# A change to a kernel

A Trainium2 kernel in raw Bass. Each change is traced through the code before it is run; then its result is given, and at the end why.

## The inputs

From the reference program:

~~~python
kernel_name = 'mk_adaln_d2_jaxref_r8_25f4c0'
~~~

The reference program's inputs, by name, type and shape:

~~~text
L0_attn_x: float32 [4, 512, 256]
L0_attn_wq: float32 [256, 256]
L0_attn_bq: float32 [256]
L0_attn_wk: float32 [256, 256]
L0_attn_bk: float32 [256]
L0_attn_wv: float32 [256, 256]
L0_attn_bv: float32 [256]
L0_attn_wo: float32 [256, 256]
L0_attn_bo: float32 [256]
L0_ffn_gate_w: float32 [256, 8]
L0_ffn_w_gate: float32 [8, 256, 176]
L0_ffn_w_up: float32 [8, 256, 176]
L0_ffn_w_down: float32 [8, 176, 256]
L0_ffn_sw_gate: float32 [256, 352]
L0_ffn_sw_up: float32 [256, 352]
L0_ffn_sw_down: float32 [352, 256]
L0_c: float32 [4, 256]
L0_wmod: float32 [256, 1536]
L1_attn_w_q: float32 [256, 2048]
L1_attn_w_kv: float32 [256, 1024]
L1_attn_w_dense: float32 [2048, 256]
L1_ffn_gate_w: float32 [32, 256]
L1_ffn_w1: float32 [32, 128, 256]
L1_ffn_w2: float32 [32, 256, 128]
L1_ffn_w3: float32 [32, 128, 256]
L1_ffn_sw1: float32 [256, 256]
L1_ffn_sw2: float32 [256, 256]
L1_ffn_sw3: float32 [256, 256]
L1_c: float32 [4, 256]
L1_wmod: float32 [256, 1536]
~~~

## The kernel

This version passes the check below. Parts that the changes do not touch are left out, as marked.

~~~python
from contextlib import ExitStack
import numpy as np
import concourse.bass as bass
from concourse import mybir
ALU = mybir.AluOpType
ACT = mybir.ActivationFunctionType
AX = mybir.AxisListType
F32 = mybir.dt.float32
F32R = mybir.dt.float32r
I32 = mybir.dt.int32
U32 = mybir.dt.uint32
P = 128
B, S, D = 4, 512, 256
KT = D // P
TT = S // P
NT = B * TT
LN_EPS = 1e-5
BIG = 3.0e38
H0, HD0 = 16, 16
GROUP0 = 4
HALF0 = H0 // 4
# ... lines 22 to 34 left out
        self.sem, self.n = sem, 0
    def up(self, by=1):
        self.n += by
        return self.sem, self.n
class Banks:
    def __init__(self, first, n):
        self.first, self.n, self.turn = first, n, 0
        self.free = {first + i: None for i in range(n)}
        self.had = {}
    def next(self):
        for _ in range(self.n):
            bank = self.first + self.turn % self.n
            self.turn += 1
            if bank not in self.had or self.free[bank] is not self.had[bank]:
                self.had[bank] = self.free[bank]
                return bank
        raise AssertionError("no bank is free at this step")
class Kernel:
    def __init__(self, nc, ins, out, stack):
        self.nc, self.ins, self.out, self.stack = nc, ins, out, stack
        self.pe, self.dve, self.act, self.pool, self.sp = nc.tensor, nc.vector, nc.scalar, nc.gpsimd, nc.sync
        self.psum = stack.enter_context(nc.psum_tensor("psum", [P, 8, 512], F32))
# ... lines 57 to 59 left out
        self.ident = self.sb(stack, "ident", [P, P])
        self.mod = [self.sb(stack, f"mod{l}", [P, 12, B]) for l in range(2)]
# ... lines 62 to 72 left out
        self.stacks = nc.dram_tensor("stacks", (B, 2, 2, 6, P // 2, S), F32).ap()
# ... lines 74 to 79 left out
    def sb(self, stack, name, shape, dtype=F32):
        return stack.enter_context(self.nc.sbuf_tensor(name, shape, dtype))
    def sem(self, name):
        if name not in self.counts:
            self.counts[name] = Count(self.stack.enter_context(self.nc.semaphore(name)))
        return self.counts[name]
# ... lines 86 to 96 left out
def begin(k):
    sp, act, pool, ins = k.sp, k.act, k.pool, k.ins
    x_in = ins["x"].rearrange("b (t p) d -> p (b t) d", p=P)
    first, ident = k.sem("dma_x0"), k.sem("dma_ident")
    act.dma_start(k.x[:, 0:TT, :], x_in[:, 0:TT, :]).then_inc(first.sem, 16)
    x0 = first.up(16)
    act.dma_start(k.ident[:, :], ins["ident"]).then_inc(ident.sem, 16)
# ... lines 104 to 114 left out
def load_rest_of_x(k):
    sp, rest = k.sp, k.sem("dma_x")
# ... lines 117 to 139 left out
def modulation(k, l, w, bank, bank_free):
    pe, dve, act = k.pe, k.dve, k.act
    c, sc, mod = k.c, k.silu_c, k.mod[l]
# ... lines 143 to 178 left out
class Norm:
    def __init__(self, k, stack, tag, l, which, n_split, n_32, n_xn=2):
        self.k, self.l, self.which, self.n_split, self.n_32 = k, l, which, n_split, n_32
        self.xn = k.sb(stack, f"xn_{tag}", [P, n_xn, D])
        self.h32 = k.sb(stack, f"h32_{tag}", [P, n_32, KT, S])
# ... lines 184 to 187 left out
        self.s_xn, self.s_xT, self.s_h = k.sem("dve_xn"), k.sem("pe_xT"), k.sem("dve_h")
        self.s_hi, self.s_lo = k.sem("act_h_hi"), k.sem("pool_h_lo")
        self.xn_free = [None] * n_xn
        self.turned, self.h_ready, self.split_ready = {}, {}, {}
        self.banks = {}
        self.split_free = [None] * max(n_split, 1)
        self.n_xn, self.xn_of = 0, {}
    def vector_stats(self, tiles, lo=0):
# ... lines 196 to 207 left out
        self.at = slice(lo, lo + len(tiles))
        self.stats = s.sem, s.n
    def scalar_sd(self):
        k, act = self.k, self.k.act
        act.wait_ge(*k.eps_ready)
        act.wait_ge(*self.stats)
        act.activation(k.lnw[:, 0, self.at], k.mv[:, self.at, 1], ACT.Sqrt,
                       bias=k.eps[:, 0:1]).then_inc(self.s_sd.sem, 1)
        self.sd = self.s_sd.up()
    def vector_rstd(self):
# ... lines 218 to 223 left out
        dve.scalar_tensor_tensor(a, var, LN_EPS, r, ALU.add, ALU.mult).then_inc(s.sem, 1)
        dve.wait_ge(*s.up())
        dve.tensor_tensor(c, a, r, ALU.mult).then_inc(s.sem, 1)
        dve.wait_ge(*s.up())
        dve.tensor_scalar(a, c, -0.5, 1.5, ALU.mult, ALU.add).then_inc(s.sem, 1)
        dve.wait_ge(*s.up())
        dve.tensor_tensor(rstd, a, r, ALU.mult).then_inc(s.sem, 1)
        dve.wait_ge(*s.up())
    def vector_xn(self, b, t, at):
        k, dve, n = self.k, self.k.dve, self.n_xn % len(self.xn_free)
        self.n_xn += 1
        if self.xn_free[n]:
            dve.wait_ge(*self.xn_free[n])
        dve.tensor_scalar(self.xn[:, n, :], k.x[:, b * TT + t, :], k.mv[:, at, 0:1], k.lnw[:, 4, at:at + 1],
                          ALU.subtract, ALU.mult).then_inc(self.s_xn.sem, 1)
        self.xn_of[b, t] = n, self.s_xn.up()
    def tensor_turn(self, b, t, banks):
        k, pe = self.k, self.k.pe
        if t == 0:
            self.banks[b] = [banks.next() for _ in range(KT)]
            for bank in self.banks[b]:
                if banks.free[bank]:
                    pe.wait_ge(*banks.free[bank])
        n, ready = self.xn_of[b, t]
        pe.wait_ge(*ready)
        for i in range(KT):
            mm = pe.transpose(k.psum[:, self.banks[b][i], t * P:(t + 1) * P], self.xn[:, n, i * P:(i + 1) * P],
                              k.ident[:, :])
        mm.then_inc(self.s_xT.sem, 1)
        self.xn_free[n] = self.turned[b] = self.s_xT.up()
    def vector_h(self, b, banks, free=None):
        k, dve, j, mod, s = self.k, self.k.dve, 3 * self.which, self.k.mod[self.l], self.s_h
        if free:
            dve.wait_ge(*free)
        dve.wait_ge(*k.mod_ready[self.l])
        dve.wait_ge(*self.turned[b])
        for i in range(KT):
            dve.tensor_scalar(self.h32[:, b % self.n_32, i, :], k.psum[:, self.banks[b][i], :],
                              mod[:, 2 * (j + 1) + i, b:b + 1], mod[:, 2 * j + i, b:b + 1],
                              ALU.mult, ALU.add).then_inc(s.sem, 1)
            banks.free[self.banks[b][i]] = self.h_ready[b, i] = s.up()
    def scalar_h(self, b, banks):
        k, act, j, mod, s = self.k, self.k.act, 3 * self.which, self.k.mod[self.l], self.k.sem("act_h")
        act.wait_ge(*k.mod_ready[self.l])
        act.wait_ge(*self.turned[b])
        for i in range(KT):
            act.activation(self.h32[:, b % self.n_32, i, :], k.psum[:, self.banks[b][i], :], ACT.Identity,
                           bias=mod[:, 2 * j + i, b:b + 1],
                           scale=mod[:, 2 * (j + 1) + i, b:b + 1]).then_inc(s.sem, 1)
            banks.free[self.banks[b][i]] = self.h_ready[b, i] = s.up()
    def scalar_hi(self, b):
        k, act, slot = self.k, self.k.act, b % self.n_split
        if self.split_free[slot]:
            act.wait_ge(*self.split_free[slot])
        for i in range(KT):
            act.wait_ge(*self.h_ready[b, i])
            act.activation(self.hh[:, slot, i, :], self.h32[:, b % self.n_32, i, :],
                           ACT.Copy).then_inc(self.s_hi.sem, 1)
            self.h_ready[b, i, "hi"] = self.s_hi.up()
    def gpsimd_lo(self, b):
        k, pool, slot = self.k, self.k.pool, b % self.n_split
        for i in range(KT):
            pool.wait_ge(*self.h_ready[b, i, "hi"])
            pool.tensor_tensor(self.hl[:, slot, i, :], self.h32[:, b % self.n_32, i, :], self.hh[:, slot, i, :],
                               ALU.subtract).then_inc(self.s_lo.sem, 1)
            self.split_ready[b] = self.s_lo.up()
    def split(self, b, i, cols=slice(0, S)):
        return self.hh[:, b % self.n_split, i, cols], self.hl[:, b % self.n_split, i, cols]
def tensor_residual(k, yT, half, bank, ready):
    pe, done = k.pe, k.sem("pe_yT")
    pe.wait_ge(*ready)
    for t in range(TT // 2):
        tile = half * (TT // 2) + t
        for i in range(KT):
            mm = pe.transpose(k.psum[:, bank, t * D + i * P:t * D + (i + 1) * P], yT[:, i, tile * P:(tile + 1) * P],
                              k.ident[:, :])
    mm.then_inc(done.sem, 1)
    return done.up()
def vector_residual(k, b, half, bank, ready):
    dve, done = k.dve, k.sem("dve_x")
    lo = b * TT + half * (TT // 2)
    xs = k.x[:, lo:lo + TT // 2, :].rearrange("p t d -> p (t d)")
    dve.wait_ge(*ready)
    dve.tensor_tensor(xs, xs, k.psum[:, bank, :], ALU.add).then_inc(done.sem, 1)
# ... lines 308 to 311 left out
def attention0(k):
    ins, psum = k.ins, k.psum
    pe, dve, act, pool, sp = k.pe, k.dve, k.act, k.pool, k.sp
    with ExitStack() as st:
        sb = lambda name, shape, dt=F32: k.sb(st, "a0_" + name, shape, dt)
        NH, NET, NW = 3, 3, 3 * D
        wo_hi, wo_lo = sb("wo_hi", [P, GROUP0 * D], F32R), sb("wo_lo", [P, GROUP0 * D], F32R)
# ... lines 319 to 337 stand in the diff
        s_small, s_const = k.sem("dma_small"), k.sem("pool_a0_const")
        s_whi, s_wlo, s_ident = k.sem("act_w_hi"), k.sem("pool_w_lo"), k.sem("act_ident")
        s_qk, s_v, s_vc, s_ropeE, s_ropeO = k.sem("pe_qk"), k.sem("pe_v"), k.sem("act_v"), k.sem("dve_rope"), k.sem("act_rope")
        s_turned, s_qkhi, s_qklo = k.sem("pool_rope"), k.sem("act_qk_hi"), k.sem("pool_qk_lo")
        s_to, s_stk = [k.sem(f"dma_qk{i}") for i in range(2)], [k.sem(f"dma_stk{i}") for i in range(NH)]
        s_s, s_max, s_ncol, s_nT, s_nrow = k.sem("pe_s"), k.sem("dve_max"), k.sem("pool_ncol"), k.sem("pe_nT"), k.sem("act_nrow")
        s_nmax = [k.sem(f"dma_nmax{i}") for i in range(2)]
        s_sT, s_e, s_pv = k.sem("pe_sT"), k.sem("act_e"), k.sem("pe_pv")
        s_cT, s_rinv, s_ctxn, s_ctx = k.sem("dve_cT"), k.sem("dve_rinv"), k.sem("pool_ctx"), k.sem("dve_ctx")
# ... lines 347 to 358 stand in the diff
        def w(i, a, z):
            return w_hi[:, i * NW + a:i * NW + z], w_lo[:, i * NW + a:i * NW + z]
        def sync_stage(j):
            src, hi, lo, c = staged[j]
            one = k.sem(f"dma_stage{j}")
            sp.dma_start(stage(j), src[:, c * S:(c + 1) * S]).then_inc(one.sem, 16)
            stage_in[j] = one.up(16)
        def scalar_stage(j):
            src, hi, lo, c = staged[j]
            act.wait_ge(*stage_in[j])
            act.activation(hi[:, c * S:(c + 1) * S], stage(j), ACT.Copy).then_inc(s_whi.sem, 1)
            stage_in[j, "hi"] = s_whi.up()
        def gpsimd_stage(j):
            src, hi, lo, c = staged[j]
            pool.wait_ge(*stage_in[j, "hi"])
            pool.tensor_tensor(lo[:, c * S:(c + 1) * S], stage(j), hi[:, c * S:(c + 1) * S],
                               ALU.subtract).then_inc(s_wlo.sem, 1)
            stage_in[j, "lo"] = s_wlo.up()
# ... lines 377 to 382 left out
        wmod_read, g.free[first] = modulation(k, 0, wmod, first, None)
        for j in range(len(staged)):
            sync_stage(j)
        sp.dma_start(rope[:, :, :], ins["rope"]).then_inc(s_small.sem, 16)
        s_small.up(16)
        sp.dma_start(bias[:, :], ins["b0_qk"]).then_inc(s_small.sem, 16)
# ... lines 389 to 404 left out
        pool.tensor_scalar(bias[:, 1:2], bias[:, 1:2], HD0 ** -0.5, None, ALU.mult).then_inc(s_const.sem, 1)
        bias_ready = s_const.up()
        act.wait_ge(*k.ident_ready)
        act.activation(ident_r[:, :], k.ident[:, :], ACT.Copy).then_inc(s_ident.sem, 1)
        ident_r_ready = s_ident.up()
        for j in range(n_w):
            scalar_stage(j)
            gpsimd_stage(j)
        w_ready = stage_in[n_w - 1, "lo"]
        pe.wait_ge(*k.ident_ready)
        def tensor_bias():
            bank = g.next()
            pe.wait_ge(*small)
            for j in (n_w, n_w + 1):
                pe.wait_ge(*stage_in[j])
            if g.free[bank]:
                pe.wait_ge(*g.free[bank])
            for m in range(KT):
                for gr in range(GROUP0):
                    c = (gr % 2) * D + m * P
                    mm = pe.matmul(psum[:, bank, m:m + 1], stage(n_w + gr // 2)[:, c:c + P], bvp[:, gr:gr + 1],
                                   start=(gr == 0), stop=(gr == GROUP0 - 1))
            mm.then_inc(s_o.sem, 1)
            return bank, s_o.up()
        def vector_bias(bank, ready):
# ... lines 430 to 437 stand in the diff
            if g.free[n]:
                pe.wait_ge(*g.free[n])
            pe.wait_ge(*norm.split_ready[b])
            if (b, i, odd) == (0, 0, 0):
                pe.wait_ge(*w_ready)
            col = (2 * i + odd) * P
            for kt in range(KT):
                mm = k.mm3(psum[:, n, :], w(kt, col, col + P), norm.split(b, kt), kt == 0, kt == KT - 1)
            mm.then_inc(s_qk.sem, 1)
# ... lines 447 to 493 stand in the diff
                for block in blocks:
                    for hh in range(2):
                        sp.dma_start(k.stacks[b, i, hh, block],
                                     qk[64 * hh:64 * hh + 64, i, x, :].bitcast(F32)).then_inc(s_to[i].sem, 16)
                        written[b, i] = qk_free[i] = s_to[i].up(16)
        def tensor_v(b, pair):
# ... lines 500 to 505 stand in the diff
                    mm = k.mm3(psum[:, n, j * D:(j + 1) * D], norm.split(b, kt, slice(t * P, (t + 1) * P)),
# ... lines 507 to 533 stand in the diff
        def tensor_scores(G, r):
            p, qt = divmod(r, TT)
            u = 8 * G + r
            n = 2 * (u % 2)
            if u >= 2:
# ... lines 539 to 545 stand in the diff
            for hh in range(2):
                rows = slice(64 * hh, 64 * hh + 48)
                mm = pe.matmul(psum[:, n + hh, :], pair[rows, 0, qt * P:(qt + 1) * P], pair[rows, 1, :], start=True,
                               stop=True)
            mm.then_inc(s_s.sem, 1)
            s_done[u] = s_s.up()
        def vector_max(G, r):
            p, qt = divmod(r, TT)
# ... lines 554 to 561 left out
        def gpsimd_ncol(G):
            pairs = ncol[:, G % 2, :, 0:2 * GROUP0].rearrange("p t (h x) -> p t h x", x=2)
# ... lines 564 to 571 left out
            pool.tensor_tensor(lo, nmax[:, G % 2], hi, ALU.subtract).then_inc(s_ncol.sem, 1)
            ncol_ready[G] = s_ncol.up()
        def tensor_nT(G):
            nT_bank[G] = n = late.next()
            if late.free[n]:
                pe.wait_ge(*late.free[n])
# ... lines 578 to 585 left out
        def scalar_nrow(G):
# ... lines 587 to 589 left out
            act.activation(nrow[:, G % 2, :], psum[0:8, nT_bank[G], :], ACT.Copy).then_inc(s_nrow.sem, 1)
            late.free[nT_bank[G]] = nrow_ready[G] = s_nrow.up()
        def gpsimd_nmax(G):
            pool.wait_ge(*nrow_ready[G])
            for p in range(2):
                pair = of(G, p)
                for hh in range(2):
                    row = 2 * (2 * p + hh)
# ... lines 598 to 611 stand in the diff
                pe.wait_ge(*ones_in)
            pair, rows = of(G, p), slice(64 * hh, 64 * hh + 50)
            pe.matmul(psum[:, 4 + hh, :], pair[rows, 1, kt * P:(kt + 1) * P], pair[rows, 0, :], start=True,
                      stop=True).then_inc(s_sT.sem, 1)
            sT_done[u] = s_sT.up()
            if G % 2 and r == 7:
                stk_free[G // 2] = sT_done[u]
        def scalar_exp(G, r, hh):
            kt, p = divmod(r, 2)
# ... lines 621 to 627 stand in the diff
            act.activation(et[:, n % NET, 2 * p + hh, :], psum[:, 4 + hh, :], ACT.Exp).then_inc(s_e.sem, 1)
            e_done[u] = s_e.up()
        def tensor_pv(G, kt):
            b, gr = divmod(G, H0 // GROUP0)
            n = TT * G + kt
            if kt == 0:
# ... lines 634 to 644 stand in the diff
            pv_done[n] = s_pv.up()
        cT_done, rinv_done, ctxn_done, ctx_done, ctxhi_done, ctx_ready = ({} for _ in range(6))
        ctx_free = [None] * GROUP0
        blocks = cT[:, :].rearrange("p (c i) -> p c i", i=32)
# ... lines 649 to 657 stand in the diff
            dve.wait_ge(*cT_done[G])
            if G:
                dve.wait_ge(*ctxn_done[G - 1])
            dve.reciprocal(rinv[:, :, :], blocks[:, :, HD0:HD0 + 1]).then_inc(s_rinv.sem, 1)
            rinv_done[G] = s_rinv.up()
        def gpsimd_normalise(G):
            pool.wait_ge(*rinv_done[G])
            pool.tensor_tensor(blocks[:, :, 0:HD0], blocks[:, :, 0:HD0],
                               rinv[:, :, :].broadcast_to([P, TT * 4, HD0]), ALU.mult).then_inc(s_ctxn.sem, 1)
# ... lines 667 to 673 left out
        def scalar_ctx(G):
            gr = G % GROUP0
            if ctx_free[gr]:
                act.wait_ge(*ctx_free[gr])
            act.wait_ge(*ctx_done[G])
            act.activation(ctx[:, 0, gr, :], ctx32[:, :], ACT.Copy).then_inc(s_ctxhi.sem, 1)
            ctxhi_done[G] = s_ctxhi.up()
        def gpsimd_ctx(G):
            gr = G % GROUP0
            pool.wait_ge(*ctxhi_done[G])
# ... lines 684 to 690 stand in the diff
                pe.wait_ge(*late.free[n])
            if (b, m) == (0, 0):
                pe.wait_ge(*stage_in[len(staged) - 1, "lo"])
            pe.wait_ge(*ctx_ready[GROUP0 * b + GROUP0 - 1])
            for gr in range(GROUP0):
                c = slice(gr * D + m * P, gr * D + (m + 1) * P)
                mm = k.mm3(psum[:, n, :], (wo_hi[:, c], wo_lo[:, c]), (ctx[:, 0, gr, :], ctx[:, 1, gr, :]), gr == 0,
                           gr == GROUP0 - 1)
            mm.then_inc(s_o.sem, 1)
            o_done[b, m] = s_o.up()
            if m == KT - 1:
                ctx_free[:] = [o_done[b, m]] * GROUP0
        def vector_out(b, m):
            if m == 0 and oT_free[0]:
                dve.wait_ge(*oT_free[0])
            dve.wait_ge(*o_done[b, m])
            dve.tensor_scalar(oT[:, m, :], psum[:, o_bank[b, m], :], bo[:, m:m + 1], k.gate[0][:, 0, m, b:b + 1],
                              ALU.add, ALU.mult).then_inc(s_ot.sem, 1)
            late.free[o_bank[b, m]] = ot_done[b] = s_ot.up()
        def tensor_back(b, half):
            y_bank[b, half] = n = late.next()
            if late.free[n]:
                pe.wait_ge(*late.free[n])
# ... lines 714 to 797 stand in the diff
                if 0 <= r < n and rest == 0:
                    yield G, r
        def tensor(s):
            for G, r in groups(s, EXP_AT, 8):
                tensor_turned(G, r, 0)
            for G, r in groups(s, 0, 8):
                tensor_scores(G, r)
            for G, r in groups(s, EXP_AT, 8):
                tensor_turned(G, r, 1)
            for G, kt in groups(s, PV_AT, TT, 2):
# ... lines 808 to 832 stand in the diff
                scalar_exp(G, r, 1)
            for G, r in groups(s, NT_AT + 1):
# ... lines 835 to 841 stand in the diff
                gpsimd_nmax(G)
            for G, r in groups(s, CTX_AT):
# ... lines 844 to 857 stand in the diff
            gpsimd(s)
            sync(s)
class Weights1:
    def __init__(self, k, stack):
        self.k = k
        sb = lambda name, shape, dt=F32: k.sb(stack, "a1_" + name, shape, dt)
# ... lines 864 to 867 left out
        self.s_hi, self.s_lo = k.sem("act_w1_hi"), k.sem("pool_w1_lo")
# ... lines 869 to 874 left out
    def sync_load(self, j):
        sp, (src, halves, c) = self.k.sp, self.chunks[j]
        if j >= 2:
            sp.wait_ge(*self.lo[j - 2])
        sp.dma_start(self.stage[:, j % 2, :], src[:, c * 512:(c + 1) * 512]).then_inc(self.s_in[j % 2].sem, 16)
        self.loaded[j] = self.s_in[j % 2].up(16)
    def scalar_hi(self, j):
        act, (src, halves, c) = self.k.act, self.chunks[j]
        act.wait_ge(*self.loaded[j])
        act.activation(halves[0][:, c * 512:(c + 1) * 512], self.stage[:, j % 2, :],
                       ACT.Copy).then_inc(self.s_hi.sem, 1)
        self.hi[j] = self.s_hi.up()
    def gpsimd_lo(self, j):
        pool, (src, halves, c) = self.k.pool, self.chunks[j]
        pool.wait_ge(*self.hi[j])
        pool.tensor_tensor(halves[1][:, c * 512:(c + 1) * 512], self.stage[:, j % 2, :],
                           halves[0][:, c * 512:(c + 1) * 512], ALU.subtract).then_inc(self.s_lo.sem, 1)
        self.lo[j] = self.s_lo.up()
def attention1(k, weights):
    ins, psum = k.ins, k.psum
    pe, dve, act, pool, sp = k.pe, k.dve, k.act, k.pool, k.sp
    with ExitStack() as st:
        sb = lambda name, shape, dt=F32: k.sb(st, "a1_" + name, shape, dt)
        norm = Norm(k, st, "a1", 1, 0, 2, 1)
# ... lines 899 to 926 left out
        kv_bank, kv_done, k_ready, v_ready = {}, {}, {}, {}
        k_free, v_free = [None] * G1, [None] * 2
        def tensor_kv(b, j):
            (is_v, i), kt = divmod(j // KT, TT), j % KT
            if kt == 0:
# ... lines 932 to 934 left out
                pe.wait_ge(*norm.split_ready[b])
# ... lines 936 to 948 left out
        def scalar_k(b, i):
# ... lines 950 to 952 left out
            act.activation(kT[:, i, 0, :], psum[:, kv_bank[b, 0, i], :], ACT.Copy).then_inc(s_khi.sem, 1)
            k_ready[b, i, "hi"] = s_khi.up()
        def vector_k(b, i):
            dve.wait_ge(*k_ready[b, i, "hi"])
            dve.tensor_tensor(kT[:, i, 1, :], psum[:, kv_bank[b, 0, i], :], kT[:, i, 0, :],
                              ALU.subtract).then_inc(s_klo.sem, 1)
            g.free[kv_bank[b, 0, i]] = k_ready[b, i] = s_klo.up()
        def scalar_v(b, t):
            if t == 0 and v_free[b % 2]:
                act.wait_ge(*v_free[b % 2])
            act.wait_ge(*kv_done[b, 1, t])
            act.activation(v[:, b % 2, t, :], psum[:, kv_bank[b, 1, t], :], ACT.Copy).then_inc(s_v.sem, 1)
            g.free[kv_bank[b, 1, t]] = v_ready[b] = s_v.up()
# ... lines 966 to 979 left out
        def scalar_q(b, h):
# ... lines 981 to 983 left out
            act.activation(q[:, h % 2, 0, :], psum[:, q_bank[b, h], :], ACT.Copy,
                           scale=-SCALE1).then_inc(s_qhi.sem, 1)
            q_done[b, h, "hi"] = s_qhi.up()
        def vector_q(b, h):
            dve.wait_ge(*q_done[b, h, "hi"])
            dve.scalar_tensor_tensor(q[:, h % 2, 1, :], psum[:, q_bank[b, h], :], -SCALE1, q[:, h % 2, 0, :],
                                     ALU.mult, ALU.subtract).then_inc(s_qlo.sem, 1)
            g.free[q_bank[b, h]] = q_ready[b, h] = s_qlo.up()
        s_done, max_done, e_done, norm_done, turn_done, et_done = {}, {}, {}, {}, {}, {}
# ... lines 993 to 1039 left out
        def tensor_turn(u):
            n, qt = 2 + u % 2, u % TT
            if u >= 2:
                pe.wait_ge(*et_done[u - 2])
            pe.wait_ge(*norm_done[u])
            for kt in range(qt + 1):
                mm = pe.transpose(psum[:, n, kt * P:(kt + 1) * P], e[:, u % NE, kt * P:(kt + 1) * P], k.ident[:, :])
            mm.then_inc(s_turn.sem, 1)
            turn_done[u] = s_turn.up()
# ... lines 1049 to 1056 left out
        pv_bank, pv_done, chi_done, ctx_ready, o_done, ot_done = {}, {}, {}, {}, {}, {}
        ctx_free, o_free, oT_free = [None] * 2, [None], [None]
# ... lines 1059 to 1087 left out
        def tensor_out(b, h, m):
            if h == 0 and m == 0 and o_free[0]:
                pe.wait_ge(*o_free[0])
            if m == 0:
                pe.wait_ge(*ctx_ready[b, h])
            if (b, h, m) == (0, 0, 0):
                pe.wait_ge(*weights.lo[n_all - 1])
            c = h * D + m * P
            mm = k.mm3(psum[:, o_banks[m], :], pair(wd, c, c + P), (ctx[:, h % 2, 0, :], ctx[:, h % 2, 1, :]), h == 0,
                       h == H1 - 1)
            if m == KT - 1:
                mm.then_inc(s_o.sem, 1)
                ctx_free[h % 2] = o_done[b, h] = s_o.up()
        def vector_out(b):
            if oT_free[0]:
                dve.wait_ge(*oT_free[0])
            dve.wait_ge(*o_done[b, H1 - 1])
            for m in range(KT):
                dve.tensor_scalar(oT[:, m, :], psum[:, o_banks[m], :], k.gate[1][:, 0, m, b:b + 1], None,
                                  ALU.mult).then_inc(s_ot.sem, 1)
                o_free[0] = ot_done[b] = s_ot.up()
        def tensor_back(b, half):
            y_bank[b, half] = n = g.next()
            if g.free[n]:
                pe.wait_ge(*g.free[n])
            oT_free[0] = y_done[b, half] = tensor_residual(k, oT, half, n, ot_done[b])
        def vector_back(b, half):
            g.free[y_bank[b, half]] = vector_residual(k, b, half, y_bank[b, half], y_done[b, half])
# ... lines 1116 to 1121 left out
        def out_at(d):
# ... lines 1123 to 1229 left out
def mixture(k, l, n_exp, picked, hid, last, weights1=None):
    ins, psum = k.ins, k.psum
# ... lines 1232 to 1240 left out
    with outer:
        sb = lambda name, shape, dt=F32: k.sb(outer, f"m{l}_" + name, shape, dt)
        norm = Norm(k, outer, f"m{l}", l, 1, 0, B, n_xn=TT)
# ... lines 1244 to 1262 left out
        NX, NY, NI = 5, 4, 16
# ... lines 1264 to 1274 left out
        with route:
            rb = lambda name, shape, dt=F32: k.sb(route, f"r{l}_" + name, shape, dt)
            NH = TT
# ... lines 1278 to 1297 left out
            sp.dma_start(before[:, :], ins["before"]).then_inc(s_before.sem, 16)
# ... lines 1299 to 1337 left out
            def scalar_router_exp(b):
# ... lines 1339 to 1341 left out
                for t in range(TT):
                    act.activation(work[:, b % 2, 0, t, :], logits(b)[:, t, :], ACT.Exp,
                                   bias=small[:, b % 2, 0, t:t + 1],
                                   accum_out=small[:, b % 2, 1, t:t + 1]).then_inc(s_rexp.sem, 1)
                    y_banks.free[lg_bank[b]] = exp_done[b] = s_rexp.up()
            def vector_router_top(b):
                ex, rest, top = work[:, b % 2, 0], work[:, b % 2, 1], tops[:, b % 2]
# ... lines 1349 to 1412 left out
            flat = lambda a: a.rearrange("p t e -> p (t e)")
            wide = lambda a: a.unsqueeze(1).broadcast_to([P, TT, E])
            run, pages, old, delta, first, shift, last_end, grown = (per[:, i, :] for i in range(8))
            at, count_bank = {}, {}
# ... lines 1417 to 1520 left out
                dve.tensor_scalar(w_at[:, :], psum[0:1, at["bank"], 0:P], float(WE), float(WS), ALU.mult,
                                  ALU.add).then_inc(s_places.sem, 1)
# ... lines 1523 to 1535 left out
            def scalar_rows(t):
                r = t % NROWS
                if rows_free[r]:
                    act.wait_ge(*rows_free[r])
                act.wait_ge(*hn_ready[t])
                act.activation(rows[:, r, :, 0:D], hn[:, t % NH, :].unsqueeze(1).broadcast_to([P, picked, D]),
                               ACT.Copy).then_inc(s_rowsa.sem, 1)
                rows_done[t, "row"] = s_rowsa.up()
# ... lines 1544 to 1721 left out
            def scalar_ys(i):
# ... lines 1723 to 1726 left out
                act.activation(ys[:, i % NY, :], psum[:, y_bank[i], 0:D], ACT.Copy,
                               scale=to[:, i % NI, 1:2]).then_inc(s_ys.sem, 1)
# ... lines 1729 to 1873 left out
        with ExitStack() as combine:
            cb = lambda name, shape, dt=F32: k.sb(combine, f"l{l}_" + name, shape, dt)
            NR, NA = 6, 4
# ... lines 1877 to 1888 left out
            def vector_sum(t):
                a, width, src = acc[:, t % NA, :], picked * D, res[:, t % NR, :]
                dve.wait_ge(*res_in[t])
                while width > D:
# ... lines 1893 to 1897 left out
                    src = a
                dve.tensor_tensor(a[:, 0:D], a[:, 0:D], gate_rows[:, t // TT, :], ALU.mult).then_inc(s_cd.sem, 1)
                acc_done[t] = s_cd.up()
            def gpsimd_sum(t):
                a, width, src = acc[:, t % NA, :], picked * D, res[:, t % NR, :]
# ... lines 1903 to 1905 left out
                while width > D:
# ... lines 1907 to 1911 left out
                    src = a
# ... lines 1913 to 2011 left out
~~~

## The check

Each version is built for the chip and then run in the instruction-level simulator with its race detector on. The run must end, and the outputs must be finite and agree with the reference within bounds. A version can fail by a data race, a semaphore race, a deadlock, NaN or inf, wrong values, a read of memory that it has not written, or a refusal by the build. The simulator fills memory that was never written with NaN and refuses most reads of bytes that still belong to an earlier tile.

## Change 1, to the kernel above

~~~diff
--- before.py
+++ after.py
@@ -319,19 +319,18 @@
         ident_r = sb("ident_r", [P, P], F32R)
         bo, bvp = sb("bo", [P, KT]), sb("bv", [P, GROUP0])
         stk = sb("stk", [P, 2, NH, HALF0, S], F32R)
-        v = sb("v", [P, B, TT, H0, 32])
+        NV = 2
+        v = sb("v", [P, NV, TT, H0, 32])
         nmax = sb("nmax", [P, 2, TT, GROUP0])
         ncol = sb("ncol", [P, 2, TT, P], F32R)
         nrow = sb("nrow", [8, 2, S], F32R)
         et = sb("et", [P, NET, GROUP0, S])
         rinv = sb("rinv", [P, TT * 4, 1])
-        early = ExitStack()
-        eb = lambda name, shape, dt=F32: k.sb(early, "a0_" + name, shape, dt)
-        norm = Norm(k, early, "a0", 0, 0, 2, 1, n_xn=TT)
-        w_hi, w_lo = eb("w_hi", [P, KT * NW], F32R), eb("w_lo", [P, KT * NW], F32R)
-        rope, bias = eb("rope", [P, 3, S]), eb("bias", [P, 4])
-        qk = eb("qk", [P, 2, 4, S], F32R)
-        early.close()
+        norm = Norm(k, st, "a0", 0, 0, 1, 1)
+        w_hi, w_lo = sb("w_hi", [P, KT * NW], F32R), sb("w_lo", [P, KT * NW], F32R)
+        rope, bias = sb("rope", [P, 3, S]), sb("bias", [P, 4])
+        qk = sb("qk", [P, 2, 4, S], F32R)
+        later = sb("turned", [P, 3, S])
         cT, ctx32 = sb("cT", [P, S]), sb("ctx32", [P, S])
         ctx = sb("ctx", [P, 2, GROUP0, S], F32R)
         oT = sb("oT", [P, KT, S])
@@ -347,12 +346,14 @@
         s_ctxhi, s_ctxlo = k.sem("act_ctx_hi"), k.sem("pool_ctx_lo")
         s_o, s_ot = k.sem("pe_o"), k.sem("dve_o")
         flat = et[:, :, :, :].rearrange("p a b c -> p (a b c)")
-        turned = flat[:, 0:6 * S].rearrange("p (i x s) -> p i x s", i=2, x=3)
+        first_two = flat[:, 0:6 * S].rearrange("p (i x s) -> p i x s", i=2, x=3)
         wmod = flat[:, 0:KT * 6 * D].rearrange("p (k n) -> p k n", k=KT)
         staged = [(ins["w0_qkv"], w_hi, w_lo, c) for c in range(KT * NW // S)]
         staged += [(ins["w0_o"], wo_hi, wo_lo, c) for c in range(GROUP0 * D // S)]
         n_w = KT * NW // S
         stage_in = {}
+        def turned(b, i):
+            return later if b else first_two[:, i]
         def stage(j):
             at = KT * 6 * D + j * S
             return flat[:, at:at + S]
@@ -430,8 +431,8 @@
             dve.wait_ge(*ready)
             dve.tensor_tensor(bo[:, :], bo[:, :], psum[:, bank, 0:KT], ALU.add).then_inc(s_ot.sem, 1)
             g.free[bank] = s_ot.up()
-        qk_bank, qk_done, v_done, v_bank, v_ready = {}, {}, {}, {}, {}
-        work_free, qk_free = [None] * 2, [None] * 2
+        qk_bank, qk_done, v_done, v_bank, v_ready, pv_done = {}, {}, {}, {}, {}, {}
+        work_free, qk_free, oT_free = [None], [None] * 2, [None]
         o_ready, e_ready, hi_ready, lo_ready, written = {}, {}, {}, {}, {}
         def tensor_qk(b, i, odd):
             qk_bank[b, i, odd] = n = g.next()
@@ -447,47 +448,49 @@
             qk_done[b, i, odd] = s_qk.up()
         def scalar_rope(b, i):
             n = qk_bank[b, i, 1]
-            if work_free[i]:
-                act.wait_ge(*work_free[i])
+            if b and work_free[0]:
+                act.wait_ge(*work_free[0])
             if (b, i) == (0, 0):
                 act.wait_ge(*bias_ready)
                 act.wait_ge(*wmod_read)
             act.wait_ge(*qk_done[b, i, 1])
-            act.activation(turned[:, i, 1, :], psum[:, n, :], ACT.Identity, bias=bias[:, 2 * i + 1:2 * i + 2],
+            act.activation(turned(b, i)[:, 1, :], psum[:, n, :], ACT.Identity, bias=bias[:, 2 * i + 1:2 * i + 2],
                            scale=1.0 if i else HD0 ** -0.5).then_inc(s_ropeO.sem, 1)
             g.free[n] = o_ready[b, i] = s_ropeO.up()
         def vector_rope(b, i):
             n = qk_bank[b, i, 0]
-            if work_free[i]:
-                dve.wait_ge(*work_free[i])
+            if b and work_free[0]:
+                dve.wait_ge(*work_free[0])
             if (b, i) == (0, 0):
                 dve.wait_ge(*bias_ready)
                 dve.wait_ge(*wmod_read)
             dve.wait_ge(*qk_done[b, i, 0])
-            dve.scalar_tensor_tensor(turned[:, i, 0, :], psum[:, n, :], bias[:, 2 * i:2 * i + 1], rope[:, i, :],
+            dve.scalar_tensor_tensor(turned(b, i)[:, 0, :], psum[:, n, :], bias[:, 2 * i:2 * i + 1], rope[:, i, :],
                                      ALU.add, ALU.mult).then_inc(s_ropeE.sem, 1)
             g.free[n] = s_ropeE.up()
             dve.wait_ge(*o_ready[b, i])
-            dve.tensor_tensor(turned[:, i, 2, :], turned[:, i, 1, :], rope[:, 2, :], ALU.mult).then_inc(s_ropeE.sem, 1)
+            dve.tensor_tensor(turned(b, i)[:, 2, :], turned(b, i)[:, 1, :], rope[:, 2, :], ALU.mult).then_inc(s_ropeE.sem, 1)
             dve.wait_ge(*s_ropeE.up())
-            dve.tensor_tensor(turned[:, i, 2, :], turned[:, i, 0, :], turned[:, i, 2, :],
+            dve.tensor_tensor(turned(b, i)[:, 2, :], turned(b, i)[:, 0, :], turned(b, i)[:, 2, :],
                               ALU.add).then_inc(s_ropeE.sem, 1)
             e_ready[b, i] = s_ropeE.up()
         def scalar_halves(b, i):
             if qk_free[i]:
                 act.wait_ge(*qk_free[i])
             act.wait_ge(*o_ready[b, i])
-            act.activation(qk[:, i, 2, :], turned[:, i, 1, :], ACT.Copy).then_inc(s_qkhi.sem, 1)
+            act.activation(qk[:, i, 2, :], turned(b, i)[:, 1, :], ACT.Copy).then_inc(s_qkhi.sem, 1)
             hi_ready[b, i, 1] = s_qkhi.up()
             act.wait_ge(*e_ready[b, i])
-            act.activation(qk[:, i, 0, :], turned[:, i, 2, :], ACT.Copy).then_inc(s_qkhi.sem, 1)
+            act.activation(qk[:, i, 0, :], turned(b, i)[:, 2, :], ACT.Copy).then_inc(s_qkhi.sem, 1)
             hi_ready[b, i, 0] = s_qkhi.up()
         def gpsimd_halves(b, i):
             for odd in (1, 0):
                 pool.wait_ge(*hi_ready[b, i, odd])
-                pool.tensor_tensor(qk[:, i, 2 * odd + 1, :], turned[:, i, 2 - odd, :], qk[:, i, 2 * odd, :],
+                pool.tensor_tensor(qk[:, i, 2 * odd + 1, :], turned(b, i)[:, 2 - odd, :], qk[:, i, 2 * odd, :],
                                    ALU.subtract).then_inc(s_qklo.sem, 1)
-                work_free[i] = lo_ready[b, i] = s_qklo.up()
+                lo_ready[b, i] = s_qklo.up()
+            if b:
+                work_free[0] = lo_ready[b, i]
         def sync_to(b, i):
             sp.wait_ge(*lo_ready[b, i])
             for x, blocks in enumerate((((0, 1), (2,), (3, 4), (5,)), ((0, 2), (1,), (3, 5), (4,)))[i]):
@@ -500,6 +503,7 @@
             v_bank[b, pair] = n = g.next()
             if g.free[n]:
                 pe.wait_ge(*g.free[n])
+            pe.wait_ge(*norm.split_ready[b])
             for j in range(2):
                 t = 2 * pair + j
                 for kt in range(KT):
@@ -507,27 +511,28 @@
                                w(kt, 2 * D, 3 * D), kt == 0, kt == KT - 1)
             mm.then_inc(s_v.sem, 1)
             v_done[b, pair] = s_v.up()
-            norm.split_free[b % 2] = v_done[b, pair]
+            norm.split_free[0] = v_done[b, pair]
         def scalar_v(b, pair):
             n = v_bank[b, pair]
             if (b, pair) == (0, 0):
                 act.wait_ge(*v_ones)
+            if b >= NV:
+                act.wait_ge(*pv_done[TT * (H0 // GROUP0) * (b - NV + 1) - 1])
             act.wait_ge(*v_done[b, pair])
-            act.activation(v[:, b, 2 * pair:2 * pair + 2, :, 0:HD0],
+            act.activation(v[:, b % NV, 2 * pair:2 * pair + 2, :, 0:HD0],
                            psum[:, n, :].rearrange("p (t h c) -> p t h c", t=2, c=HD0), ACT.Copy).then_inc(s_vc.sem, 1)
             g.free[n] = v_ready[b] = s_vc.up()
         stk_in, stk_free = {}, {}
-        def gpsimd_stack(half):
+        def gpsimd_stack(half, i):
             b, slot = half // 2, half % NH
-            if half >= NH:
+            if half >= NH and i == 0:
                 pool.wait_ge(*stk_free[half - NH])
-            for i in range(2):
-                pool.wait_ge(*written[b, i])
-                for hh in range(2):
-                    src = k.stacks[b, i, hh].bitcast(F32R).rearrange("k (i p) s -> (k i) p s", p=2 * HALF0)
-                    pool.dma_start(stk[64 * hh:64 * hh + 48, i, slot],
-                                   src[:, HALF0 * (half % 2):HALF0 * (half % 2 + 1), :]).then_inc(s_stk[slot].sem, 16)
-                    stk_in[half] = s_stk[slot].up(16)
+            pool.wait_ge(*written[b, i])
+            for hh in range(2):
+                src = k.stacks[b, i, hh].bitcast(F32R).rearrange("k (i p) s -> (k i) p s", p=2 * HALF0)
+                pool.dma_start(stk[64 * hh:64 * hh + 48, i, slot],
+                               src[:, HALF0 * (half % 2):HALF0 * (half % 2 + 1), :]).then_inc(s_stk[slot].sem, 16)
+                stk_in[half] = s_stk[slot].up(16)
         s_done, max_done, ncol_ready, nT_bank, nT_done, nrow_ready, nmax_in = ({} for _ in range(7))
         def of(G, p):
             return stk[:, :, (G // 2) % NH, 2 * (G % 2) + p]
@@ -539,7 +544,7 @@
                 pe.wait_ge(*max_done[u - 2])
             else:
                 for bank in (n, n + 1):
-                    pe.wait_ge(*g.free[bank])
+                    pe.wait_ge(*g_first.free[bank])
             if r == 0:
                 pe.wait_ge(*stk_in[G // 2])
             pair = of(G, p)
@@ -598,14 +603,14 @@
                     pool.dma_start(pair[64 * hh + 48:64 * hh + 50, 0, :],
                                    nrow[row:row + 2, G % 2, :]).then_inc(s_nmax[G % 2].sem, 16)
                     nmax_in[G] = s_nmax[G % 2].up(16)
-        sT_done, e_done, pv_done = {}, {}, {}
+        sT_done, e_done = {}, {}
         def tensor_turned(G, r, hh):
             kt, p = divmod(r, 2)
             u = 2 * (8 * G + r) + hh
             if u >= 2:
                 pe.wait_ge(*e_done[u - 2])
             else:
-                pe.wait_ge(*g.free[4 + hh])
+                pe.wait_ge(*g_first.free[4 + hh])
             if r == 0:
                 pe.wait_ge(*nmax_in[G])
             if u == 0:
@@ -621,7 +626,7 @@
             u, n = 2 * (8 * G + r) + hh, TT * G + kt
             if u == 0:
                 act.wait_ge(*stage_in[len(staged) - 1, "lo"])
-                act.wait_ge(*lo_ready[B - 1, 1])
+                act.wait_ge(*lo_ready[0, 1])
             if n >= NET and p == 0 and hh == 0:
                 act.wait_ge(*pv_done[n - NET])
             act.wait_ge(*sT_done[u])
@@ -634,11 +639,11 @@
                 if G:
                     pe.wait_ge(*cT_done[G - 1])
                 else:
-                    pe.wait_ge(*g.free[6])
+                    pe.wait_ge(*g_first.free[6])
                 pe.wait_ge(*v_ready[b])
             pe.wait_ge(*e_done[4 * n + 3])
             for j in range(GROUP0):
-                mm = pe.matmul(psum[32 * j:32 * j + 32, 6, :], v[:, b, kt, GROUP0 * gr + j, :],
+                mm = pe.matmul(psum[32 * j:32 * j + 32, 6, :], v[:, b % NV, kt, GROUP0 * gr + j, :],
                                et[:, n % NET, j, :], start=(kt == 0), stop=(kt == TT - 1),
                                tile_position=(0, 32 * j), skip_group_check=True)
             mm.then_inc(s_pv.sem, 1)
@@ -649,9 +654,6 @@
         def vector_sums(G):
             if G:
                 dve.wait_ge(*ctx_done[G - 1])
-            else:
-                dve.wait_ge(*written[B - 1, 0])
-                dve.wait_ge(*written[B - 1, 1])
             dve.wait_ge(*pv_done[TT * G + TT - 1])
             dve.transpose(cT[:, :], psum[:, 6, :]).then_inc(s_cT.sem, 1)
             cT_done[G] = s_cT.up()
@@ -684,7 +686,6 @@
             pool.tensor_tensor(ctx[:, 1, gr, :], ctx32[:, :], ctx[:, 0, gr, :], ALU.subtract).then_inc(s_ctxlo.sem, 1)
             ctx_ready[G] = s_ctxlo.up()
         o_bank, o_done, ot_done, y_bank, y_done = {}, {}, {}, {}, {}
-        oT_free = [None]
         def tensor_out(b, m):
             o_bank[b, m] = n = late.next()
             if late.free[n]:
@@ -714,84 +715,84 @@
             oT_free[0] = y_done[b, half] = tensor_residual(k, oT, half, n, ot_done[b])
         def vector_back(b, half):
             late.free[y_bank[b, half]] = vector_residual(k, b, half, y_bank[b, half], y_done[b, half])
-        def early_tensor(b):
-            if b:
-                for i in range(2):
-                    for odd in (1, 0):
-                        tensor_qk(b - 1, i, odd)
-            if b < B:
-                for t in range(TT):
-                    norm.tensor_turn(b, t, g)
-        def early_tensor_v(b):
-            if b:
-                for half in range(2):
-                    tensor_v(b - 1, half)
-        def early_vector_norm(b):
-            if 0 < b < B:
-                norm.vector_rstd()
-            if b < B:
-                for t in range(TT):
-                    norm.vector_xn(b, t, t)
-            if b + 1 < B:
-                norm.vector_stats(range((b + 1) * TT, (b + 2) * TT))
-        def early_vector(b):
-            if b == 1:
-                vector_bias(*bias_at)
-            if b:
-                for i in range(2):
-                    vector_rope(b - 1, i)
-            if b < B:
-                norm.vector_h(b, g, norm.split_ready.get(b - 1))
-        def early_scalar_rope(b):
-            if b:
-                scalar_rope(b - 1, 0)
-                scalar_rope(b - 1, 1)
-        def early_scalar(b):
-            if b + 1 < B:
-                norm.scalar_sd()
-            if b:
-                for i in range(2):
-                    scalar_halves(b - 1, i)
-                for half in range(2):
-                    scalar_v(b - 1, half)
-            if b < B:
-                norm.scalar_hi(b)
-            if b == 1:
-                for j in range(n_w, len(staged)):
-                    scalar_stage(j)
-        def early_gpsimd(b):
-            if b:
-                for i in range(2):
-                    gpsimd_halves(b - 1, i)
-            if b == 2:
-                gpsimd_stack(0)
-                gpsimd_stack(1)
-            if b < B:
-                norm.gpsimd_lo(b)
-            if b == 1:
-                for j in range(n_w, len(staged)):
-                    gpsimd_stage(j)
-        def early_sync(b):
-            if b:
-                for i in range(2):
-                    sync_to(b - 1, i)
-        for b in range(B + 1):
-            if b == 1:
-                bias_at = tensor_bias()
-            early_vector_norm(b)
-            early_tensor(b)
-            early_scalar_rope(b)
-            early_vector(b)
-            early_tensor_v(b)
-            early_scalar(b)
-            early_gpsimd(b)
-            early_sync(b)
+        for n in range(TT):
+            norm.vector_xn(0, n, n)
+            norm.tensor_turn(0, n, g)
+        norm.vector_h(0, g)
+        norm.scalar_hi(0)
+        norm.gpsimd_lo(0)
+        bias_at = tensor_bias()
+        for i in range(2):
+            for odd in (1, 0):
+                tensor_qk(0, i, odd)
+        for half in range(2):
+            tensor_v(0, half)
+        for i in range(2):
+            scalar_rope(0, i)
+            vector_rope(0, i)
+            scalar_halves(0, i)
+            gpsimd_halves(0, i)
+            sync_to(0, i)
+        norm.vector_stats(range(TT, NT), TT)
+        norm.scalar_sd()
+        norm.vector_rstd()
+        vector_bias(*bias_at)
+        for half in range(2):
+            scalar_v(0, half)
+        for half in range(2):
+            for i in range(2):
+                gpsimd_stack(half, i)
+        for j in range(n_w, len(staged)):
+            scalar_stage(j)
+            gpsimd_stage(j)
+        h_bank, h_turned, h_done, hi_done, half_ready = {}, {}, {}, {}, {}
+        def tensor_rows(b, half):
+            h_bank[b, half] = n = late.next()
+            if late.free[n]:
+                pe.wait_ge(*late.free[n])
+            for t in range(2):
+                at, ready = norm.xn_of[b, 2 * half + t]
+                pe.wait_ge(*ready)
+                for i in range(KT):
+                    c = i * 2 * P + t * P
+                    mm = pe.transpose(psum[:, n, c:c + P], norm.xn[:, at, i * P:(i + 1) * P], k.ident[:, :])
+                mm.then_inc(norm.s_xT.sem, 1)
+                norm.xn_free[at] = h_turned[b, half] = norm.s_xT.up()
+        def scalar_rows(b, half):
+            n, s, cols = h_bank[b, half], k.sem("act_h"), slice(half * 2 * P, (half + 1) * 2 * P)
+            if half == 0:
+                act.wait_ge(*lo_of_split[b - 1])
+                act.wait_ge(*norm.split_free[0])
+            act.wait_ge(*h_turned[b, half])
+            for i in range(KT):
+                act.activation(norm.h32[:, 0, i, cols], psum[:, n, i * 2 * P:(i + 1) * 2 * P], ACT.Identity,
+                               bias=k.mod[0][:, i, b:b + 1], scale=k.mod[0][:, 2 + i, b:b + 1]).then_inc(s.sem, 1)
+                late.free[n] = h_done[b, half] = s.up()
+        def scalar_rows_hi(b, half):
+            cols = slice(half * 2 * P, (half + 1) * 2 * P)
+            act.wait_ge(*h_done[b, half])
+            act.activation(norm.hh[:, 0, :, cols], norm.h32[:, 0, :, cols], ACT.Copy).then_inc(norm.s_hi.sem, 1)
+            hi_done[b, half] = norm.s_hi.up()
+        def gpsimd_rows_lo(b, half):
+            cols = slice(half * 2 * P, (half + 1) * 2 * P)
+            pool.wait_ge(*hi_done[b, half])
+            pool.tensor_tensor(norm.hl[:, 0, :, cols], norm.h32[:, 0, :, cols], norm.hh[:, 0, :, cols],
+                               ALU.subtract).then_inc(norm.s_lo.sem, 1)
+            lo_of_split[b] = norm.split_ready[b] = norm.s_lo.up()
+        lo_of_split = {0: norm.split_ready[0]}
         NG = B * H0 // GROUP0
         PER_BATCH = 8 * H0 // GROUP0
         NCOL_AT, NT_AT, EXP_AT, PV_AT, CTX_AT = 8, 9, 13, 16, 23
-        OUT_AT, BACK_AT = (53, 55), (59, 61)
+        OUT_AT, BACK_AT, LAST_AT = (53, 55), (61, 69), ((52, 54), (56, 58))
         late = Banks(7, 1)
         late.free[7] = g.free[7]
+        g_first, g = g, late
+        XN_AT, ROWS_AT, QK_AT, V_AT = (-3, -2, 1, 2), (-1, 3), (7, 11, 15, 19), (13, 27)
+        def ahead(s, at):
+            for b in range(1, B):
+                d = s - PER_BATCH * (b - 1)
+                if d in at:
+                    yield b, at.index(d)
         def groups(s, at, n=1, every=1):
             for G in range(NG):
                 r, rest = divmod(s - 8 * G - at, every)
@@ -808,25 +809,37 @@
                 tensor_pv(G, kt)
             for G, r in groups(s, NT_AT):
                 tensor_nT(G)
+            for b, half in ahead(s, ROWS_AT):
+                tensor_rows(b, half)
+            for b, j in ahead(s, QK_AT):
+                tensor_qk(b, j // 2, 1 - j % 2)
+            for b, half in ahead(s, V_AT):
+                tensor_v(b, half)
             for b in range(B):
                 d = s - PER_BATCH * b
-                if d in OUT_AT:
-                    tensor_out(b, OUT_AT.index(d))
-                if d in BACK_AT:
-                    tensor_back(b, BACK_AT.index(d))
+                out_at, back_at = LAST_AT if b == B - 1 else (OUT_AT, BACK_AT)
+                if d in out_at:
+                    tensor_out(b, out_at.index(d))
+                if d in back_at:
+                    tensor_back(b, back_at.index(d))
         def vector(s):
             for G, r in groups(s, 0, 8):
                 vector_max(G, r)
+            for b, n in ahead(s, XN_AT):
+                norm.vector_xn(b, n, b * TT + n)
+            for b, i in ahead(s, (QK_AT[1] + 1, QK_AT[3] + 1)):
+                vector_rope(b, i)
             for G, r in groups(s, CTX_AT):
                 vector_sums(G)
             for G, r in groups(s, CTX_AT + 2):
                 vector_ctx(G)
             for b in range(B):
                 d = s - PER_BATCH * b - 1
-                if d in OUT_AT:
-                    vector_out(b, OUT_AT.index(d))
-                if d in BACK_AT:
-                    vector_back(b, BACK_AT.index(d))
+                out_at, back_at = LAST_AT if b == B - 1 else (OUT_AT, BACK_AT)
+                if d in out_at:
+                    vector_out(b, out_at.index(d))
+                if d in back_at:
+                    vector_back(b, back_at.index(d))
         def scalar(s):
             for G, r in groups(s, EXP_AT, 8):
                 scalar_exp(G, r, 0)
@@ -835,7 +848,21 @@
                 scalar_nrow(G)
             for G, r in groups(s, CTX_AT + 3):
                 scalar_ctx(G)
+            for b, half in ahead(s, ROWS_AT):
+                scalar_rows(b, half)
+            for b, half in ahead(s, tuple(d + 1 for d in ROWS_AT)):
+                scalar_rows_hi(b, half)
+            for b, i in ahead(s, (QK_AT[0] + 1, QK_AT[2] + 1)):
+                scalar_rope(b, i)
+            for b, i in ahead(s, (QK_AT[1] + 2, QK_AT[3] + 2)):
+                scalar_halves(b, i)
+            for b, half in ahead(s, tuple(d + 1 for d in V_AT)):
+                scalar_v(b, half)
         def gpsimd(s):
+            for b, half in ahead(s, tuple(d + 2 for d in ROWS_AT)):
+                gpsimd_rows_lo(b, half)
+            for b, i in ahead(s, (QK_AT[1] + 3, QK_AT[3] + 3)):
+                gpsimd_halves(b, i)
             for G, r in groups(s, NCOL_AT):
                 gpsimd_ncol(G)
             for G, r in groups(s, NT_AT + 1):
@@ -844,14 +871,17 @@
                 gpsimd_normalise(G)
             for G, r in groups(s, CTX_AT + 4):
                 gpsimd_ctx(G)
-            half, rest = divmod(s + 18, 16)
-            if 2 <= half < 2 * B and rest == 0:
-                gpsimd_stack(half)
+            for b, i in ahead(s, (19, 26)):
+                gpsimd_stack(2 * b, i)
+            for b, i in ahead(s, (29, 30)):
+                gpsimd_stack(2 * b + 1, i)
         def sync(s):
+            for b, i in ahead(s, (QK_AT[1] + 4, QK_AT[3] + 4)):
+                sync_to(b, i)
             j, rest = divmod(s - 4, 4)
             if rest == 0 and 0 <= j < len(k.fills):
                 fill_slots(k, j, s_done[s])
-        for s in range(PER_BATCH * B + 31):
+        for s in range(XN_AT[0], PER_BATCH * B + 31):
             tensor(s)
             vector(s)
             scalar(s)
~~~

### Trace

1. Hunks in order.
 - Allocations: `v` goes from `B` slots to `NV = 2`; the `early` stack is gone, so norm, `w_hi/w_lo`, `rope`, `bias` and `qk` live in `st`; `Norm` gets one split slot and two `xn` slots; `later` [P,3,S] is new.
 - `turned` becomes a function: `first_two` (in `et`) for batch 0, `later` otherwise.
 - `work_free` shrinks to one entry; `pv_done` and `oT_free` move up.
 - Rope and halves use `turned(b, i)`.
 - `tensor_v` waits for `split_ready`; `scalar_v` writes `b % NV` behind a `pv_done` wait.
 - `gpsimd_stack` is split by `i`.
 - First-use waits read `g_first.free`; the exp wait is `lo_ready[0, 1]`; `vector_sums` loses its `written` waits.
 - The early loop becomes a batch-0 prologue; batches 1 to 3 run as `ahead` work in the main loop through bank 7, which starts at s = -3; new `tensor_rows`, `scalar_rows`, `scalar_rows_hi`, `gpsimd_rows_lo`; new schedule constants.

2. Space. Visible new a0 bytes per partition: wo 8192, ident_r 512, bo and bv 24, stk 49152, v 16384, nmax 128, ncol 4096, nrow 4096, et 24576, rinv 64: 107224. Norm is 2048+4096+8192 = 14336, w 12288, rope and bias 6160, qk 16384, later 6144: 55312. cT, ctx32, ctx, oT: 24576. Sum 187112. With x (16 tiles × 256 × 4 = 16384), ident and mod it is 204392. The Trainium skill gives about 208 KiB usable, so about 8400 bytes remain for unseen small tensors. The old visible peak was 107224+16384+59408 = 183016, so growth is 4096. Lines 62 to 72 are left out; no overflow is shown.

3. Prologue banks. Is some `g_first.free[...]` None when waited on? Lines 377 to 382 are left out, but `late.free[7] = g.free[7]` points to eight banks. If `first` is bank 0, the turns take 1, 2, the bias 3, qk 4 to 7, and v reuses 0 and 1. Bank 0 was freed by `modulation`; banks 1 and 2 by `vector_h`. `next` therefore accepts both, and `vector_bias`, the ropes and `scalar_v` give 3 to 7, 0 and 1 entries before the loop. Without a call for `first`, nine calls still cover all eight.

4. Rebinding `g_first, g = g, late`: nested functions read the enclosing name at call time, so `tensor_qk`, `tensor_v`, ropes and `scalar_v` in the loop use `late`, as needed. `g_first` is assigned before the first call that reads it.

5. Bank 7, with `PER_BATCH = 32`. `next()` raises unless the entry was replaced since the last use. Acquisition steps mod 32: nT 1, 9, 17, 25; rows 31, 3; qk 7, 11, 15, 19; v 13, 27; out 53, 55 → 21, 23; back 61, 69 → 29, 5. That is each odd number once. Replacements: rows in the same step (scalar follows tensor); qk odd at 8 and 16, qk even at 12 and 20; v at 14, 28; nT, out and back one step later. Every one precedes the next odd step. Last batch: `LAST_AT` gives s = 148, 150, 152, 154; the last nT is 129 and the last batch-2 back 133. `ctx_ready[15]` is made at 120+27 = 147, `ot_done[3]` at 151, the final back vector at 155, and the loop ends at 158. Each PE user has `pe.wait_ge(*late.free[n])` or the `g` form, so no bank conflict follows.

6. Norm rows. xn at -3, -2 fill slots 0, 1; rows at -1 set `xn_free`; xn at 1, 2 wait on it; rows at 3 read them. Batch 2: 29, 30, then 31. The `at` index `b * TT + n` matches `vector_stats(range(TT, NT), TT)`, which sets `self.at` to 4..15. The interior of `vector_stats` and the sizes of `mv` and `lnw` are left out.
 Column layout: tile t, half i is written at `i*256 + t*128` and read as `i*256:(i+1)*256` into `cols`; maximum column 512. Bias `i`, scale `2 + i` equal what `scalar_h` uses with j = 0.
 Does ACT read `mod[0]` unordered? `scalar_rows` has no `mod_ready` wait, but ACT passed `act.wait_ge(*self.h_ready[b, i])` in `scalar_hi(0)`, and DVE produced that after `dve.wait_ge(*k.mod_ready[self.l])`. That orders it.

7. Single split slot. Can `h32`, `hh` or `hl` be overwritten while read? `scalar_rows(b, 0)` waits for `lo_of_split[b - 1]` (Pool has read `h32` and `hh`) and `norm.split_free[0]`, the last V of b-1: step 27 against rows at 31. QK reads end earlier on PE, where the Trainium skill says matmuls complete in program order. Hi and lo writes follow on chained semaphores. `split_ready[b]` is set at 5, QK starts at 7.

8. `later` is shared by i = 0 and i = 1. (1,0) is its first writer. (1,1): scalar at 16, vector at 20, both waiting `work_free[0] = lo_ready[1, 0]` from Pool at 14. Pool's subtraction followed ACT's hi copies, which followed DVE's last op through `e_ready`, so every reader is covered. (2,0) at 40 waits for `lo_ready[1, 1]` from 22.

9. Batch-0 `turned` lies in `et[0:3072]`, staging in 3072 to 5632 of 6144. The first exp waits for the last staging lo and for `lo_ready[0, 1]`; Pool increments `s_qklo` for (0,0) earlier, so the count includes it. `tensor_bias` read a stage on PE before the score matmul that exp waits for. The old wait on batch 3 would be needless here, since batches 1 to 3 do not touch `et` for rope.

10. `v` slots. For b = 2 the wait is `pv_done[4*4*1 - 1]` = 15, i.e. G = 3, kt = 3, issued at 24+16+6 = 46; `scalar_v(2, 0)` is also step 46, after tensor. For b = 3: index 31, step 78, and scalar_v at 64+14 = 78. Both exist just in time, and exp for n = 15 was issued at 44, so ACT is not blocked on itself. `v_ready[b]` comes at 32(b-1)+28, the first PV at 32b+16. The ones columns are written in lines not shown; `scalar_v` only writes `0:HD0`, so they persist in both slots.

11. Stacks. `written` at 15 and 23, stack half 2b at 19 and 26, half 2b+1 at 29 and 30; scores use them at 32b and 32b+16. Slot reuse: `stk_free[h]` is set at 16h+28. Half 3 at 29 needs 28; half 4 at 51 needs 44; half 5 at 61 needs 60; half 6 at 83 needs 76; half 7 at 93 needs 92. The i == 0 wait covers i == 1 on the same queue. `s_to[i]` counts: the next batch's DMAs follow `scalar_halves`, which waits for `qk_free[i]`, the previous total. `s_stk` is separated by `stk_free`. No count can be filled by another transfer.

12. Removed waits: `written[B-1, *]` in `vector_sums` protected `cT` over the `early` memory; now `cT` is separate. Other removed guards, `split_ready.get(b - 1)` in `vector_h` and the two-entry work list, are replaced in steps 7 and 8.

13. Deadlock. Every wait value is a pair already returned by `up`, hence from an instruction emitted earlier, and each queue runs in emission order. No cycle can form. Negative s yields nothing from `groups`; `fill_slots` needs j ≥ 0.

14. Residual. `xn(b)` reads x by 32(b-1)+2; `vector_residual(b, …)` starts at 32b+62, on the same DVE with semaphores between. `oT`: batch b's first write at 32b+54 waits for the second back of b-1, at 32b+37. How later phases reuse these addresses is left out.

15. Weighing: no fault follows from the printed lines. The riskiest new access is `scalar_v` overwriting a live `v` slot, closed by `act.wait_ge(*pv_done[TT * (H0 // GROUP0) * (b - NV + 1) - 1])`. Remaining doubt lies in unseen space and in later memory reuse. The forecast is a pass.

Verdict before the run: it passes the check (chance of passing: 80 in 100).

### Result

The version passed the check. It also gave the right result on a Trainium2 chip.

## Why change 1 passed

A near version failed with a data race:

~~~text
RaceCondition: Single-core race (core 0)
READ(a0_ctx) without proper synchronization with prior op WRITE(a0_ctx) which is Activation instruction #153, but this READ is only synchronized with Activation instructions through #152.
Prior Instruction I-1816 : ACT Activation wait:S[dve_ctx]>=5 out=[dt.float32r@a0_ctx_set:[[4096, 128], [1, 512]]] in=[dt.float32@a0_ctx32_set:[[512, 128], [1, 512]], 0, 1, 0] func=ActivationFunctionType.Copy  update:S[act_ctx_hi]++1
[cut]
~~~

From that version to this one:

~~~diff
--- before.py
+++ after.py
@@ -784,9 +784,9 @@
         PER_BATCH = 8 * H0 // GROUP0
         NCOL_AT, NT_AT, EXP_AT, PV_AT, CTX_AT = 8, 9, 13, 16, 23
-        OUT_AT, BACK_AT, LAST_AT = (55, 59), (61, 69), ((52, 54), (56, 58))
+        OUT_AT, BACK_AT, LAST_AT = (53, 55), (61, 69), ((52, 54), (56, 58))
         late = Banks(7, 1)
         late.free[7] = g.free[7]
         g_first, g = g, late
-        XN_AT, ROWS_AT, QK_AT, V_AT = (-3, -2, 1, 2), (-1, 3), (7, 11, 15, 19), (13, 21)
+        XN_AT, ROWS_AT, QK_AT, V_AT = (-3, -2, 1, 2), (-1, 3), (7, 11, 15, 19), (13, 27)
         def ahead(s, at):
             for b in range(1, B):
~~~

The place where it could most easily have broken is the four-slot `ctx`, indexed by `gr = G % GROUP0`. `scalar_ctx(4)` rewrites slot 0 at step 8·4+23+3 = 58. Its guard `if ctx_free[gr]:` is tested while the code is emitted, and `ctx_free` is filled only by `tensor_out(b, KT - 1)`. With `OUT_AT` (53, 55) that call for batch 0 comes at 55, before 58, so the wait is emitted. It is also late enough for `ctx_ready[3]`, made at 24+27 = 51. Batches 1 and 2 repeat this 32 steps on; the last batch has no later group.

The near version had (55, 59). At step 58 `ctx_free[0]` was still `None`, so no wait on PE existed, and `tensor_out(0, 1)` at 59 read slot 0 behind `ctx_ready[3]` and the bank wait on `late.free[7]`, set by `scalar_nrow(6)`, which `scalar(58)` emits before `scalar_ctx(4)`; neither covers that write. The message fits: the unordered write waits for `S[dve_ctx]>=5`, the fifth group, and writes the first 512 columns of `a0_ctx`. The reader is not named; likely it is that matmul, since `gpsimd_ctx` waits for `ctxhi_done`. The `V_AT` edit 21 → 27 trades odd steps of bank 7 with the moved output.

The deciding rule comes from the code: a guard taken from a Python list protects only if the list was filled earlier in emission.

The trace in hindsight. Incomplete: no step tests `ctx` slot reuse by `scalar_ctx(4)` at 58 against `tensor_out(0, 1)` at 55, the spot where the near version broke; step 5 checks the output steps only for bank 7, `ctx_ready[15]` and `ot_done[3]`. Steps 5, 7, 8, 10 and 11 do close the reuses that they treat, and their counts hold. Step 14 is false for the last batch: "starts at 32b+62" gives 158, but `LAST_AT` makes it 96+57 = 153; "first write at 32b+54" gives 150, but it is 149. Its orderings survive. Steps 2, 3, 6, 10 and 14 touch left-out lines. The build's success settles the space doubt of step 2; the pass shows no fault from the later memory reuse left open in step 14.

To carry over. When steps of a hand-written schedule move, check for each reused slot that the call filling its free list is emitted before the next writer tests that list; here `tensor_out(b, 1)` must precede `scalar_ctx(4b + 4)`.
